# Split high/low down projections for the feed-forward steps outside the scan window, with their operands overlaid on the scan's SBUF buffers

A Trainium2 kernel in raw Bass, reviewed for correctness before it was run.

## The reference

~~~python
import numpy as np
import jax
import jax.numpy as jnp
def _softmax(x, axis=-1):
    return jax.nn.softmax(x, axis=axis)
def _gelu(x):
    return jax.nn.gelu(x, approximate=True)
def _silu(x):
    return jax.nn.silu(x)
def _sigmoid(x):
    return jax.nn.sigmoid(x)
def _layernorm(x, axis=-1, eps=1e-05):
    m = jnp.mean(x, axis=axis, keepdims=True)
    v = jnp.var(x, axis=axis, keepdims=True)
    return (x - m) / jnp.sqrt(v + eps)
def _scatter_add(tgt, idx, src, axis=0):
    return tgt.at[idx].add(src)
def _segment_sum(src, seg, n):
    return jax.ops.segment_sum(src, seg, n)
kernel_name = 'mk_macaron_d1_jaxref_r4_55c593'
def setup_inputs(seed: int=0):
    np.random.seed(seed)
    _w = jnp.asarray
    def _L0_attn_setup():
        import jax, jax.numpy as jnp
        import numpy as np
        B, L, D = (4, 512, 512)
        E, N, DT, DC = (1024, 16, 128, 4)
        EPS = 1e-05
        key = jax.random.key(seed)
        ks = jax.random.split(key, 12)
        s = lambda k, shape, scale: jax.random.normal(k, shape, jnp.float32) * scale
        return {'x': jax.random.normal(ks[0], (B, L, D), jnp.float32), 'norm_w': jnp.ones((D,), jnp.float32), 'W_skip': s(ks[1], (E, D), 0.02), 'W_in': s(ks[2], (E, D), 0.02), 'conv_w': s(ks[3], (E, 1, DC), 0.1), 'conv_b': jnp.zeros((E,), jnp.float32), 'Wd1': s(ks[4], (DT, E), 0.02), 'Wd2': s(ks[5], (E, DT), 0.02), 'bd2': jnp.zeros((E,), jnp.float32), 'WB': s(ks[6], (N, E), 0.02), 'WC': s(ks[7], (N, E), 0.02), 'A_log': s(ks[8], (E, N), 0.5), 'W_D': jnp.ones((E,), jnp.float32), 'W_out': s(ks[9], (D, E), 0.02)}
    _L0_attn_in = _L0_attn_setup()
    def _L0_ffn_setup():
        import jax, jax.numpy as jnp
        import numpy as np
        def _sparsify_2to4(h):
            B, S, I = h.shape
            g = h.reshape(B, S, I // 4, 4)
            a = jnp.abs(g)
            _, idx = jax.lax.top_k(a, 2)
            pos = jnp.arange(4)
            mask = (pos == idx[..., 0:1]) | (pos == idx[..., 1:2])
            return (g * mask.astype(g.dtype)).reshape(B, S, I)
        key = jax.random.key(seed)
        k1, k2, k3, k4 = jax.random.split(key, 4)
        B, S, H, I = (4, 512, 512, 2048)
        x = jax.random.normal(k1, (B, S, H), dtype=jnp.float32)
        w_gate = jax.random.normal(k2, (H, I), dtype=jnp.float32) / np.sqrt(H)
        w_up = jax.random.normal(k3, (H, I), dtype=jnp.float32) / np.sqrt(H)
        w_down = jax.random.normal(k4, (I, H), dtype=jnp.float32) / np.sqrt(I)
        return {'x': x, 'w_gate': w_gate, 'w_up': w_up, 'w_down': w_down}
    _L0_ffn_in = _L0_ffn_setup()
    _d = {'L0_attn_x': _L0_attn_in['x'], 'L0_attn_norm_w': _L0_attn_in['norm_w'], 'L0_attn_W_skip': _L0_attn_in['W_skip'], 'L0_attn_W_in': _L0_attn_in['W_in'], 'L0_attn_conv_w': _L0_attn_in['conv_w'], 'L0_attn_conv_b': _L0_attn_in['conv_b'], 'L0_attn_Wd1': _L0_attn_in['Wd1'], 'L0_attn_Wd2': _L0_attn_in['Wd2'], 'L0_attn_bd2': _L0_attn_in['bd2'], 'L0_attn_WB': _L0_attn_in['WB'], 'L0_attn_WC': _L0_attn_in['WC'], 'L0_attn_A_log': _L0_attn_in['A_log'], 'L0_attn_W_D': _L0_attn_in['W_D'], 'L0_attn_W_out': _L0_attn_in['W_out'], 'L0_ffn_w_gate': _L0_ffn_in['w_gate'], 'L0_ffn_w_up': _L0_ffn_in['w_up'], 'L0_ffn_w_down': _L0_ffn_in['w_down']}
    _x0 = _d['L0_attn_x']
    _d['L0_attn_x'] = jax.random.normal(jax.random.fold_in(jax.random.key(seed), 1), (8, 512, 512), dtype=_x0.dtype)
    del _x0
    return _d
def reference(L0_attn_x, L0_attn_norm_w, L0_attn_W_skip, L0_attn_W_in, L0_attn_conv_w, L0_attn_conv_b, L0_attn_Wd1, L0_attn_Wd2, L0_attn_bd2, L0_attn_WB, L0_attn_WC, L0_attn_A_log, L0_attn_W_D, L0_attn_W_out, L0_ffn_w_gate, L0_ffn_w_up, L0_ffn_w_down):
    def _L0_attn_ref(x, norm_w, W_skip, W_in, conv_w, conv_b, Wd1, Wd2, bd2, WB, WC, A_log, W_D, W_out):
        import jax, jax.numpy as jnp
        import numpy as np
        B, L, D = (4, 512, 512)
        E, N, DT, DC = (1024, 16, 128, 4)
        EPS = 1e-05
        xn = x * jax.lax.rsqrt(jnp.mean(x * x, axis=-1, keepdims=True) + EPS) * norm_w
        skip = xn @ W_skip.T
        u = xn @ W_in.T
        uc = jax.lax.conv_general_dilated(u.transpose(0, 2, 1), conv_w, (1,), [(DC - 1, 0)], dimension_numbers=('NCH', 'OIH', 'NCH'), feature_group_count=E)
        u = jax.nn.silu(uc.transpose(0, 2, 1) + conv_b)
        delta = jax.nn.softplus(u @ Wd1.T @ Wd2.T + bd2)
        Bt = u @ WB.T
        Ct = u @ WC.T
        A = -jnp.exp(A_log)
        def step(h, inps):
            d_l, b_l, c_l, u_l = inps
            h = jnp.exp(d_l[..., None] * A) * h + (d_l * u_l)[..., None] * b_l[:, None, :]
            y_l = jnp.einsum('ben,bn->be', h, c_l)
            return (h, y_l)
        h0 = jnp.zeros((x.shape[0], E, N), u.dtype)
        _, ys = jax.lax.scan(step, h0, (delta.transpose(1, 0, 2), Bt.transpose(1, 0, 2), Ct.transpose(1, 0, 2), u.transpose(1, 0, 2)))
        y = ys.transpose(1, 0, 2)
        y = (y + u * W_D) * jax.nn.silu(skip)
        return y @ W_out.T
    def _L0_ffn_ref(x, w_gate, w_up, w_down):
        import jax, jax.numpy as jnp
        import numpy as np
        def _sparsify_2to4(h):
            B, S, I = h.shape
            g = h.reshape(B, S, I // 4, 4)
            a = jnp.abs(g)
            _, idx = jax.lax.top_k(a, 2)
            pos = jnp.arange(4)
            mask = (pos == idx[..., 0:1]) | (pos == idx[..., 1:2])
            return (g * mask.astype(g.dtype)).reshape(B, S, I)
        h = jax.nn.silu(jnp.einsum('bsh,hi->bsi', x, w_gate)) * jnp.einsum('bsh,hi->bsi', x, w_up)
        h_sparse = _sparsify_2to4(h)
        return jnp.einsum('bsi,ih->bsh', h_sparse, w_down)
    x = L0_attn_x
    x = x + 0.5 * _L0_ffn_ref(_layernorm(x, axis=-1), L0_ffn_w_gate, L0_ffn_w_up, L0_ffn_w_down)
    x = x + _L0_attn_ref(_layernorm(x, axis=-1), L0_attn_norm_w, L0_attn_W_skip, L0_attn_W_in, L0_attn_conv_w, L0_attn_conv_b, L0_attn_Wd1, L0_attn_Wd2, L0_attn_bd2, L0_attn_WB, L0_attn_WC, L0_attn_A_log, L0_attn_W_D, L0_attn_W_out)
    x = x + 0.5 * _L0_ffn_ref(_layernorm(x, axis=-1), L0_ffn_w_gate, L0_ffn_w_up, L0_ffn_w_down)
    return x
_drawn_inputs = setup_inputs
def setup_inputs(seed=0):
    import zlib
    import numpy as np
    out = dict(_drawn_inputs(seed))
    spreads = {'L0_attn_norm_w': (1.0, 0.2),
     'L0_attn_conv_b': (0.0, 0.1),
     'L0_attn_bd2': (0.0, 0.1),
     'L0_attn_W_D': (1.0, 0.2)}
    factors = {}
    for name, (base, spread) in spreads.items():
        noise = np.random.default_rng([zlib.crc32(name.encode()), seed]).standard_normal(out[name].shape)
        drawn = base * np.exp(spread * noise) if base else spread * noise
        out[name] = jnp.asarray(drawn.astype(out[name].dtype))
    for name, factor in factors.items():
        out[name] = (out[name] * factor).astype(out[name].dtype)
    return out
~~~

## The kernel before

This version passed the check below.

Parts that the change does not touch are left out, as marked.

~~~python
import numpy as np
import concourse.bass as bass
from concourse import mybir
from contextlib import ExitStack
B, L, D = 8, 512, 512
E, N, DT, DC = 1024, 16, 128, 4
I = 2048
P = 128
KD = D // P
KE = E // P
HE = KE // 2
CHUNKS = KE // 2
QUADS = I // (4 * P)
STEP = 2 * QUADS
FFN = QUADS * STEP
GROUPS = 2 * N
HALF = N * HE
UNITS = 2 * HALF
RING = 4
BANKS = 2
EXP_LEAD = 1
MAINS = 2
SIDES = 3
SLOTS = 3
RAWS = 8
AHEAD = SLOTS - 1
ROWS = 3
EPS = 1e-05
C_NORM = 0
C_CW = C_NORM + KD
C_CB = C_CW + KE * DC
C_BD = C_CB + KE
C_AL = C_BD + KE
C_WD = C_AL + KE * N
SMALL = C_WD + KE
ORDER = (("G", 0), ("G", 1), ("G", 2), ("G", 3), ("F", 0), ("G", 4), ("F", 1), ("G", 5), ("F", 2), ("G", 6), ("F", 3),
         ("G", 7), ("F", 4), ("F", 5), ("F", 6), ("F", 7))
PRODUCTS = len(ORDER) * FFN
G_HOME = ("g", "r1", "g", "r1", "g", "g", "g", "g")
F_HOME = ("r0", "r1", "r0", "r1", "r0", "r1", "g", "r0")
WIN_TICKS, DOWN_TICKS = (3, 3, 4, 4), (6, 7, 8, 9)
PAUSES = {0: 9, 34: 1, 43: 1, 47: 7, 224: 3, 448: 1, 480: 24}
LAST_TICKS = 12
X1_TICKS = 11
LEAD = 8
STARTS = (67, 131, 191, 253, 310, 363, 407, 454, 511)
SLOW = {"dt": 6, "bc": 6, "dl": 8, "first": 10, "du": 11}
FAST = {"dt": 4, "bc": 4, "dl": 5, "first": 6, "du": 7}
AT_START = {"dt": 6, "bc": 6, "dl": 7, "first": 8, "du": 9}
SPLIT_AT = 10
class Plan:
    def __init__(self):
        self.product_at, self.tick_of = [], {}
        for n in range(PRODUCTS):
            self.product_at += [None] * PAUSES.get(n, 0)
            self.tick_of[n] = len(self.product_at)
            self.product_at.append(n)
        self.product_at += [None] * LAST_TICKS
        self.ticks = len(self.product_at)
        self.jobs_at = [[] for _ in range(self.ticks)]
        self.base = [self.tick_of[STEP * s + STEP - 1] for s in range(PRODUCTS // STEP)]
        self.ffn_start = {self.tick_of[FFN * i]: i for i in range(len(ORDER))}
        self.ffn_of = {key: i for i, key in enumerate(ORDER)}
        self.middle = [(a + b) // 2 for a, b in zip(STARTS, STARTS[1:])]
        self.place_projections()
        norms = [(self.tick_of[FFN * i] - LEAD, kind, b, LEAD) for i, (kind, b) in enumerate(ORDER)]
        norms += [(self.norm_m[b], "M", b, LEAD) for b in range(B)]
        norms.sort()
        for (a, *_, span), (b, *_) in zip(norms, norms[1:]):
            assert a + LEAD <= b, (a, b)
        self.norms = [(kind, b) for _, kind, b, _ in norms]
        self.norm_of = {key: i for i, key in enumerate(self.norms)}
        self.scale_at = {}
        for i, (tick, kind, b, _) in enumerate(norms):
            self.jobs_at[tick].append(("msum", i))
            self.jobs_at[tick + 1].append(("mean", i))
            self.jobs_at[tick + 3].append(("vsum", i))
# ... lines 78 to 185 left out
def gate_of(pair):
    return 4 * (pair // 2) + pair % 2
def share(units, k, parts):
    at = lambda j: units.start + (len(units) * j + parts - 1) // parts
    return range(at(k), at(k + 1))
def build(nc, x_in, ffn_w, down_w, mam_w, out_w, wdt_in, wbc_in, wd2_in, small_in, out):
    f32, r32, bf16 = mybir.dt.float32, mybir.dt.float32r, mybir.dt.bfloat16
    ALU, ACT = mybir.AluOpType, mybir.ActivationFunctionType
    ctx = ExitStack()
    plan = Plan()
    index = plan.index
    with ctx:
        def sb(name, shape, dt=f32):
            return ctx.enter_context(nc.sbuf_tensor(name, shape, dt))
        def pb(name):
            return ctx.enter_context(nc.psum_tensor(name, [P, L], f32))
        bc_dram = nc.dram_tensor("bc_dram", [2, 2 * N, L], f32).ap()
        x1_dram = nc.dram_tensor("x1_dram", [B, P, KD, L], f32).ap()
        skip_dram = nc.dram_tensor("skip_dram", [B, P, KE, L], f32).ap()
        u_dram = nc.dram_tensor("u_dram", [2, P, KE, L], f32).ap()
        mam_dram = nc.dram_tensor("mam_dram", [2, KE, P, KE, P], f32).ap()
        wdt_dram = nc.dram_tensor("wdt_dram", [P, KE, P], f32).ap()
        wout_dram = nc.dram_tensor("wout_dram", [CHUNKS, P, KE, P], f32).ap()
        hl_dram = nc.dram_tensor("hl_dram", [QUADS, 4, 2, P, 2, KD, P], f32).ap()
        wunit = [sb(f"wunit{k}", [P, 2, KD, P], r32) for k in range(SLOTS)]
        wdown = [sb(f"wdown{t}", [P, 4, P]) for t in range(KD)]
# ... lines 212 to 221 left out
        zlo = sb("zlo", [P, KD, L], r32)
        zm = sb("zm", [P, KD, L])
        xhi = sb("xhi", [P, KD, L], r32)
        xlo = sb("xlo", [P, KD, L], r32)
        h = [sb(f"h{k}", [P, 4, L]) for k in range(2)]
        ab = sb("ab", [P, 3, L])
        cmp = sb("cmp", [P, 6, L], bf16)
        signs = sb("signs", [P, 2, P], bf16)
        fold = sb("fold", [P, 2 * N])
        y = sb("y", [P, KE, L])
        delta = sb("delta", [P, KE, L])
        du = sb("du", [P, KE, L])
        Bb = [sb(f"Bb{k}", [P, L]) for k in range(ROWS)]
        Cb = [sb(f"Cb{k}", [P, L]) for k in range(ROWS)]
        db = [sb(f"db{k}", [P, L]) for k in range(RING)]
        pr = [sb(f"pr{k}", [P, L]) for k in range(RING)]
        cv = [sb(f"cv{k}", [P, L]) for k in range(2)]
        skb = sb("skb", [P, L])
        sq = sb("sq", [P, KD, L])
        parts, rt, rs = sq[:, 0, :], sq[:, 1, :], sq[:, 2, :]
        dts = sb("dts", [P, L])
        raw_x = [delta[:, k, :].rearrange("p (k m) -> p k m", k=KD) for k in range(KE)]
        raw = [y[:, k, :].rearrange("p (k m) -> p k m", k=KD) for k in range(RAWS)]
        bcs, bcp = cv[0][0:2 * N, :], cv[1][:]
        halves = (slice(0, HE), slice(HE, KE))
        main = [pb(f"main{k}") for k in range(MAINS)]
        side = [pb(f"side{k}") for k in range(SIDES)]
        mag = pb("mag")
        decay = [pb(f"decay{k}") for k in range(BANKS)]
        sem = {name: ctx.enter_context(nc.semaphore(name)) for name in (
            "product_ready", "side_ready", "gate_read", "up_read", "part_ready",
            "magnitude_ready", "compared",
            "squares_ready", "quarter_ready", "root_ready", "scaled", "high_part_ready", "normed_ready",
            "decay_ready", "input_ready", "state_ready", "weighted_ready", "sum_ready",
            "conv_begun", "conv_step", "u_ready",
            "first_term_ready", "du_ready", "gated_ready",
            "const_ready", "aneg_ready", "high_ready", "split_ready",
            "x_high_ready", "x_low_ready", "mam_high_ready", "mam_split_ready", "mam_stored_0", "mam_stored_1", "mam_copied",
            *(f"mam_raw_{k}" for k in range(KE)),
            "params_loaded", "x_loaded_g", "x_loaded_r1", "x1_stored", "m_loaded", "res_loaded_0", "res_loaded_1", "out_stored",
            "skip_stored", "u_stored_0", "u_stored_1", "u_loaded_0", "u_loaded_1", "u_loaded_2",
            "skip_loaded_0", "skip_loaded_1", "bc_stored",
            *(f"side_read_{k}" for k in range(SIDES)),
            *(f"b_loaded_{k}" for k in range(ROWS)), *(f"c_loaded_{k}" for k in range(ROWS)),
            *(f"unit_loaded_{k}" for k in range(SLOTS)), *(f"raw_loaded_{k}" for k in range(RAWS)),
            *(f"split_stored_{k}" for k in range(SLOTS)), *(f"down_loaded_{t}" for t in range(KD)),
            *(f"mam_loaded_{k}" for k in range(2)))}
        PARAMS, CONSTANTS = 3, 17
        block = ctx.enter_context(nc.Block())
        def wait_job(eng, key):
            eng.wait_ge(sem["side_ready"], index[key] + 1)
        def wait_read(eng, key):
            k = index[key]
            eng.wait_ge(sem[f"side_read_{k % SIDES}"], k // SIDES + 1)
        def conv_of(b, e):
            return cv[e % 2][:] if b else du[:, e, :]
        def split_of(tick):
            w, odd = divmod(tick - SPLIT_AT, 2)
            return None if odd or not 0 <= w < 2 * KE else w
        def gates_in(b, half):
            return halves[0 if b == B - 1 else half]
        def wait_delta(eng, b, half):
            for e in range(HE * half, HE * half + HE):
                wait_read(eng, ("dl", b, e))
        def bank_of(key):
            return side[index[key] % SIDES]
        def read_of(key):
            return sem[f"side_read_{index[key] % SIDES}"]
        def u_stores(b, e):
# ... lines 291 to 294 left out
        def _(sp):
# ... lines 296 to 305 left out
            def load_down(s, t):
                sp.dma_start(wdown[t][:], down_w[s % QUADS, t]).then_inc(sem[f"down_loaded_{t}"], 16)
            def load_mam(g):
                kind, b, *c = plan.mam[g]
# ... lines 310 to 342 left out
            for tick in range(plan.ticks):
# ... lines 344 to 388 left out
                for b in range(B):
                    g_end = plan.end_of("G", b)
                    f_end = plan.end_of("F", b)
                    if tick == g_end:
                        for t in (KD - 2, KD - 1):
                            wait_read(sp, ("down", 4 * plan.ffn_of["G", b] + 3, t))
                        sp.dma_start(x1_dram[b], res[G_HOME[b]][:]).then_inc(sem["x1_stored"], 16)
                    if tick == g_end + 2:
# ... lines 397 to 409 left out
                    if tick == f_end and b == B - 1:
                        for t in range(KD):
                            wait_read(sp, ("down", 4 * plan.ffn_of["F", b] + 3, t))
                            sp.dma_start(out[b][:, t, :], res[F_HOME[b]][:, t, :]).then_inc(sem["out_stored"], 16)
                    elif tick == f_end:
                        for t in (KD - 2, KD - 1):
                            wait_read(sp, ("down", 4 * plan.ffn_of["F", b] + 3, t))
                        sp.dma_start(out[b], res[F_HOME[b]][:]).then_inc(sem["out_stored"], 16)
                    if tick == f_end + 2 and b < 5 and F_HOME[b] == F_HOME[b + (3 if b == 4 else 2)]:
# ... lines 419 to 426 left out
                for b in range(B):
                    if tick == plan.middle[b] + 1:
                        sp.wait_ge(sem["skip_stored"], 16 * KE * (b + 1))
                        sp.wait_ge(sem["decay_ready"], UNITS * b + HALF)
                        sp.dma_start(delta[:, gates_in(b, 0), :], skip_dram[b][:, halves[0], :]).then_inc(sem["skip_loaded_0"], 16)
                    if b == B - 1 and tick == plan.middle[b] + 4:
                        sp.wait_ge(sem["gated_ready"], KE * b + HE)
                        sp.dma_start(delta[:, gates_in(b, 1), :], skip_dram[b][:, halves[1], :]).then_inc(sem["skip_loaded_1"], 16)
                    if b < B - 1 and tick == STARTS[b + 1] + 1:
                        sp.wait_ge(sem["decay_ready"], UNITS * (b + 1))
                        sp.dma_start(delta[:, gates_in(b, 1), :], skip_dram[b][:, halves[1], :]).then_inc(sem["skip_loaded_1"], 16)
                        sp.wait_ge(sem["input_ready"], UNITS * (b + 1))
                        sp.dma_start(du[:, halves[1], :], u_dram[(b + 1) % 2][:, halves[1], :]).then_inc(sem["u_loaded_2"], 16)
                    if b + 1 < B and tick == max(plan.out_at[b, 0] + KD, plan.tick_of_job["in", b + 1, KE - 1] + 6):
                        for k in range(2):
                            sp.wait_ge(sem[f"u_stored_{k}"], 16 * 4 * (b + 1))
                        sp.wait_ge(sem["input_ready"], UNITS * b + HALF)
                        sp.dma_start(du[:, halves[0], :], u_dram[(b + 1) % 2][:, halves[0], :]).then_inc(sem["u_loaded_0"], 16)
                        wait_job(sp, ("out", b, 0, KD - 1))
# ... lines 446 to 450 left out
        def _(pe):
            def product(n):
                i = n // FFN
                if n >= MAINS:
                    pe.wait_ge(sem["up_read" if is_up(n - MAINS) else "gate_read"], pair_of(n - MAINS) + 1)
                if i == 0:
                    pe.wait_ge(sem["split_ready"], n + 1)
                else:
                    pe.wait_ge(sem[f"unit_loaded_{n % SLOTS}"], 16 * ((n - FFN) // SLOTS + 1))
                hi, lo = wunit[n % SLOTS][:, 0], wunit[n % SLOTS][:, 1]
                for k in range(KD):
                    if n % FFN == 0:
                        pe.wait_ge(sem["normed_ready"], KD * i + k + 1)
                    nc.tensor.matmul(main[n % MAINS][:], hi[:, k, :], zhi[:, k, :], start=(k == 0), stop=False)
                    nc.tensor.matmul(main[n % MAINS][:], hi[:, k, :], zlo[:, k, :], start=False, stop=False)
                    mm = nc.tensor.matmul(main[n % MAINS][:], lo[:, k, :], zhi[:, k, :], start=False, stop=(k == KD - 1))
                mm.then_inc(sem["product_ready"], 1)
            def side_bank(key):
                k = index[key]
                if k >= SIDES:
                    pe.wait_ge(sem[f"side_read_{k % SIDES}"], k // SIDES)
                return side[k % SIDES]
            def quarters(key, x):
                bank = side_bank(key)
                for k in range(KD):
                    mm = nc.tensor.matmul(bank[2 * N * k:2 * N * (k + 1), :], ones[:], x[:, k, :], start=True, stop=True)
                    mm.then_inc(sem["quarter_ready" if k < KD - 1 else "side_ready"], 1)
            def sum_x(key):
                kind, b = plan.norms[key[1]]
                if kind == "G":
                    pe.wait_ge(sem[f"x_loaded_{G_HOME[b]}"], 16 * loads_of(G_HOME[b], kind, b))
                if kind == "F":
                    for t in (KD - 2, KD - 1):
                        wait_read(pe, ("out", b, 1, t))
                if kind == "M":
                    if b:
                        pe.wait_ge(sem["m_loaded"], 16 * b)
                    else:
                        for t in (KD - 2, KD - 1):
                            wait_read(pe, ("down", 3, t))
                quarters(key, {"G": res[G_HOME[b]], "F": res[F_HOME[b]], "M": zm if b else res["g"]}[kind])
            def sum_squares(key):
                pe.wait_ge(sem["squares_ready"], key[1] + 1)
                quarters(key, sq)
            def total(key):
                bank = side_bank(key)
                wait_read(pe, ({"mean": "msum", "var": "vsum"}[key[0]], key[1]))
                nc.tensor.matmul(bank[:], pick[:], parts, start=True, stop=True).then_inc(sem["side_ready"], 1)
            def wins(key):
                _, s, j = key
                bank = side_bank(key)
                if j == 0:
                    pe.wait_ge(sem["compared"], 3 * s + 3)
                for k, (c, sign) in enumerate((((0, 0), (1, 0), (3, 0)), ((0, 1), (2, 0), (4, 0)),
                                               ((1, 0), (2, 0), (5, 1)), ((3, 0), (4, 0), (5, 0)))[j]):
                    mm = nc.tensor.matmul(bank[:], signs[:, sign, :], cmp[:, c, :], start=(k == 0), stop=(k == 2))
                mm.then_inc(sem["side_ready"], 1)
            def down(key):
                _, s, t = key
                bank = side_bank(key)
                if t == 0:
                    for j in range(4):
                        wait_read(pe, ("win", s, j))
                pe.wait_ge(sem[f"down_loaded_{t}"], 16 * (s + 1))
                for j in range(4):
                    mm = nc.tensor.matmul(bank[:], wdown[t][:, j, :], h[s % 2][:, j, :], start=(j == 0), stop=(j == 3))
                mm.then_inc(sem["side_ready"], 1)
            def weights(key):
                g = plan.mam_index[key]
                pe.wait_ge(sem[f"mam_loaded_{g % 2}"], 16 * (g // 2 + 1))
                return wmam[g % 2]
            def project(key):
# ... lines 523 to 525 left out
                for k in range(KD):
                    if kind == "in" and e == 0:
                        pe.wait_ge(sem["x_low_ready"], KD * b + k + 1)
                    nc.tensor.matmul(bank[:], w[:, k, :], xhi[:, k, :], start=(k == 0), stop=False)
                    nc.tensor.matmul(bank[:], w[:, k, :], xlo[:, k, :], start=False, stop=False)
                    mm = nc.tensor.matmul(bank[:], w[:, KD + k, :], xhi[:, k, :], start=False, stop=(k == KD - 1))
                mm.then_inc(sem["side_ready"], 1)
            def project_out(key):
                _, b, half, t = key
                bank = side_bank(key)
                for c in range(2):
                    w = weights(("out", b, 2 * half + c))
                    for odd in range(2):
                        e = HE * half + 2 * c + odd
                        pe.wait_ge(sem["gated_ready"], KE * b + e + 1)
                        mm = nc.tensor.matmul(bank[:], w[:, odd * KD + t, :].bitcast(f32), y[:, e, :], start=(c + odd == 0), stop=(c + odd == 2))
                mm.then_inc(sem["side_ready"], 1)
            def u_of(b, e):
                return y[:, e - HE, :] if b and e >= HE else du[:, e, :]
            def wait_u(b, e):
                if b == 0:
                    pe.wait_ge(sem["u_ready"], e + 1)
                elif e % HE == 0:
                    pe.wait_ge(sem[f"u_loaded_{e // HE}"], 16 * b)
            def dt_low(key):
                b = key[1]
                bank = side_bank(key)
                w = weights(("dt", b))
                for e in range(KE):
                    wait_u(b, e)
                    mm = nc.tensor.matmul(bank[:], w[:, e, :].bitcast(f32), u_of(b, e), start=(e == 0), stop=(e == KE - 1))
                mm.then_inc(sem["side_ready"], 1)
            def b_and_c(key):
                b = key[1]
                bank = side_bank(key)
                for e in range(KE):
                    rows = slice(2 * N * (e % 4), 2 * N * (e % 4 + 1))
                    mm = nc.tensor.matmul(bank[rows, :], wbc[:, e, :], u_of(b, e), start=(e < 4), stop=(e >= 4))
                    if KE - 4 <= e < KE - 1:
                        mm.then_inc(sem["part_ready"], 1)
                mm.then_inc(sem["side_ready"], 1)
            def fold_parts(key):
                bank = side_bank(key)
                wait_read(pe, ("bc", key[1]))
                nc.tensor.matmul(bank[0:2 * N, :], fold[:], bcp, start=True, stop=True).then_inc(sem["side_ready"], 1)
            def dt_high(key):
                _, b, e = key
                bank = side_bank(key)
                wait_read(pe, ("dt", b))
                nc.tensor.matmul(bank[:], wd2[:, e * P:(e + 1) * P], dts[:], start=True, stop=True).then_inc(sem["side_ready"], 1)
            def run_side(key):
                kind = key[0]
                if kind == "msum":
                    sum_x(key)
                elif kind == "vsum":
                    sum_squares(key)
                elif kind in ("mean", "var"):
                    total(key)
                elif kind == "win":
                    wins(key)
                elif kind == "down":
                    down(key)
                elif kind in ("in", "skip"):
                    project(key)
                elif kind == "out":
                    project_out(key)
                elif kind == "dt":
                    dt_low(key)
                elif kind == "bc":
                    b_and_c(key)
                elif kind == "fold":
                    fold_parts(key)
                else:
                    dt_high(key)
            pe.wait_ge(sem["params_loaded"], 16 * PARAMS)
            pe.wait_ge(sem["const_ready"], CONSTANTS)
            for tick in range(plan.ticks):
                n = plan.product_at[tick]
# ... lines 604 to 611 left out
        def _(act):
# ... lines 613 to 629 left out
            def load_rows(m):
# ... lines 631 to 633 left out
                if m % GROUPS < 2:
                    act.wait_ge(sem["bc_stored"], 16 * (b + 1))
                act.dma_start(Bb[m % ROWS][:], bc_dram[b % 2][n:n + 1, :].broadcast_to([P, L])).then_inc(sem[f"b_loaded_{m % ROWS}"], 16)
                act.dma_start(Cb[m % ROWS][:], bc_dram[b % 2][N + n:N + n + 1, :].broadcast_to([P, L])).then_inc(sem[f"c_loaded_{m % ROWS}"], 16)
            def silu(pair):
                s, j = divmod(pair, 4)
                act.wait_ge(sem["product_ready"], gate_of(pair) + 1)
                if j == 0 and s >= 2:
                    wait_job(act, ("down", s - 2, KD - 1))
                nc.scalar.activation(h[s % 2][:, j, :], main[gate_of(pair) % MAINS][:], ACT.Silu).then_inc(sem["gate_read"], 1)
            def magnitude(pair):
# ... lines 645 to 654 left out
            def split_high(n):
                act.wait_ge(sem[f"raw_loaded_{n % RAWS}"], 16 * (n // RAWS + 1))
                if n >= SLOTS:
                    act.wait_ge(sem["product_ready"], n - SLOTS + 1)
                    act.wait_ge(sem[f"split_stored_{n % SLOTS}"], 16 * (n // SLOTS))
                nc.scalar.activation(wunit[n % SLOTS][:, 0], raw[n % RAWS], ACT.Copy).then_inc(sem["high_ready"], 1)
            def input_high(i):
                act.wait_ge(sem["scaled"], plan.norm_of[ORDER[i]] + 1)
                if i:
                    act.wait_ge(sem["product_ready"], FFN * i)
                for k in range(KD):
                    nc.scalar.activation(zhi[:, k, :], zm[:, k, :], ACT.Copy).then_inc(sem["high_part_ready"], 1)
            def split_mam_high(w):
                act.wait_ge(sem[f"mam_raw_{w % KE}"], 16 * (w // KE + 1))
                if w >= 2:
                    act.wait_ge(sem[f"mam_stored_{w % 2}"], 16 * (w // 2))
                nc.scalar.activation(wmam[w % 2][:, 0:KD, :], raw_x[w % KE], ACT.Copy).then_inc(sem["mam_high_ready"], 1)
            def x_high(b):
                act.wait_ge(sem["scaled"], plan.norm_of["M", b] + 1)
                if b:
                    wait_job(act, ("skip", b - 1, KE - 1))
                for k in range(KD):
                    nc.scalar.activation(xhi[:, k, :], zm[:, k, :], ACT.Copy).then_inc(sem["x_high_ready"], 1)
            def copy_quarters(key):
                kind, i = key
                wait_job(act, key)
                act.wait_ge(sem["quarter_ready"], (KD - 1) * (2 * i + (kind == "vsum") + 1))
                if kind == "msum" and i:
                    act.wait_ge(sem["scaled"], i)
                nc.scalar.activation(parts, bank_of(key)[:], ACT.Copy).then_inc(read_of(key), 1)
            def squares(i):
                wait_read(act, ("mean", i))
                nc.scalar.activation(sq[:], zm[:], ACT.Square).then_inc(sem["squares_ready"], 1)
            def root(key):
                i = key[1]
                double = plan.norms[i][0] == "M"
# ... lines 691 to 714 left out
            def copy_dt(key):
                wait_job(act, key)
                nc.scalar.activation(dts[:], bank_of(key)[:], ACT.Copy).then_inc(read_of(key), 1)
            def copy_parts(key):
                b = key[1]
                wait_job(act, key)
                act.wait_ge(sem["part_ready"], 3 * (b + 1))
                nc.scalar.activation(bcp, bank_of(key)[:], ACT.Copy).then_inc(read_of(key), 1)
            def copy_bc(key):
                wait_job(act, key)
                nc.scalar.activation(bcs, bank_of(key)[0:2 * N, :], ACT.Copy).then_inc(read_of(key), 1)
            def copy_delta(key):
                _, b, e = key
# ... lines 728 to 749 left out
            act.wait_ge(sem["aneg_ready"], 1)
            nc.scalar.mul(aneg[:], aneg[:], -1.0).then_inc(sem["aneg_ready"], 1)
            act.wait_ge(sem["aneg_ready"], 2)
            for n in range(AHEAD):
                split_high(n)
            last = None
            for tick in range(plan.ticks):
                units = plan.units_at[tick]
                n = plan.product_at[tick]
                done = plan.product_at[tick - 1] if tick else None
                jobs = plan.jobs_at[tick - 1] if tick else []
                if tick == STARTS[0]:
                    for m in range(2):
                        load_rows(m)
                for key in jobs:
                    if key[0] in ("msum", "vsum"):
                        copy_quarters(key)
                if done is not None and done % 4 == 1:
                    silu(pair_of(done) - 1)
                    silu(pair_of(done))
                upto(share(units, 0, 4).stop)
                if last is not None and is_up(last):
                    magnitude(pair_of(last))
                last = done
                if tick in plan.ffn_start:
                    input_high(plan.ffn_start[tick])
                if tick in plan.split_x_at:
                    x_high(plan.split_x_at[tick])
                if n is not None and n + AHEAD < FFN:
                    split_high(n + AHEAD)
                if split_of(tick) is not None:
                    split_mam_high(split_of(tick))
                upto(share(units, 1, 4).stop)
                for key in jobs:
                    if key[0] == "in":
                        first_tap(key)
                    if key[0] == "skip":
                        silu_skip(key)
                    if key[0] == "dt":
                        copy_dt(key)
                    if key[0] == "bc":
                        copy_parts(key)
                    if key[0] == "fold":
                        copy_bc(key)
                    if key[0] == "dl":
# ... lines 795 to 810 left out
        def _(dve):
            def centre(key):
# ... lines 813 to 817 left out
                nc.vector.tensor_tensor(zm[:], x[:],
                                        bank_of(key)[:].unsqueeze(1).broadcast_to([P, KD, L]), ALU.subtract).then_inc(read_of(key), 1)
            def scale(i):
                dve.wait_ge(sem["root_ready"], i + 1)
# ... lines 822 to 828 left out
            def input_low(i):
                for k in range(KD):
                    dve.wait_ge(sem["high_part_ready"], KD * i + k + 1)
                    nc.vector.tensor_tensor(zlo[:, k, :], zm[:, k, :], zhi[:, k, :], ALU.subtract).then_inc(sem["normed_ready"], 1)
            def x_low(b):
                for k in range(KD):
                    dve.wait_ge(sem["x_high_ready"], KD * b + k + 1)
                    nc.vector.tensor_tensor(xlo[:, k, :], zm[:, k, :], xhi[:, k, :], ALU.subtract).then_inc(sem["x_low_ready"], 1)
            def split_mam_low(w):
                dve.wait_ge(sem["mam_high_ready"], w + 1)
                nc.vector.tensor_tensor(wmam[w % 2][:, KD:KE, :], raw_x[w % KE], wmam[w % 2][:, 0:KD, :],
                                        ALU.subtract).then_inc(sem["mam_split_ready"], 1)
            def split_low(n):
                dve.wait_ge(sem["high_ready"], n + 1)
                nc.vector.tensor_tensor(wunit[n % SLOTS][:, 1], raw[n % RAWS], wunit[n % SLOTS][:, 0],
                                        ALU.subtract).then_inc(sem["split_ready"], 1)
            def multiply(pair):
                s, j = divmod(pair, 4)
# ... lines 847 to 850 left out
            def compare(pair):
# ... lines 852 to 854 left out
                if j == 1 and s:
                    wait_job(dve, ("win", s - 1, 3))
                nc.vector.tensor_tensor(cmp[:, first:first + j, :], ab[:, 0:j, :], mag[:].unsqueeze(1).broadcast_to([P, j, L]),
                                        ALU.is_ge).then_inc(sem["compared"], 1)
# ... lines 859 to 864 left out
            def add_down(key):
# ... lines 866 to 869 left out
                if s % QUADS:
                    wait_read(dve, ("down", s - 1, t))
                nc.vector.scalar_tensor_tensor(x[:, t, :], bank_of(key)[:], 0.5, x[:, t, :], ALU.mult, ALU.add).then_inc(read_of(key), 1)
            def add_out(key):
# ... lines 874 to 881 left out
            def scan(u):
                dve.wait_ge(sem["decay_ready"], u + 1)
                dve.wait_ge(sem["input_ready"], u + 1)
                nc.vector.tensor_tensor_scan(decay[u % BANKS][:], decay[u % BANKS][:], db[u % RING][:], 0.0, ALU.mult,
                                             ALU.add).then_inc(sem["state_ready"], 1)
            def times_c(u):
                m = u // HE
                if u % HE == 0:
                    dve.wait_ge(sem[f"c_loaded_{m % ROWS}"], 16 * (m // ROWS + 1))
                dve.wait_ge(sem["state_ready"], u + 1)
                if u >= RING:
                    dve.wait_ge(sem["sum_ready"], u - RING + 1)
                nc.vector.tensor_tensor(pr[u % RING][:], decay[u % BANKS][:], Cb[m % ROWS][:], ALU.mult).then_inc(sem["weighted_ready"], 1)
            def begin(units):
                for u in units:
# ... lines 897 to 912 left out
            def gate(b, half):
                dve.wait_ge(sem["sum_ready"], UNITS * b + HALF * (half + 1))
                dve.wait_ge(sem[f"skip_loaded_{half}"], 16 * (b + 1))
                for k in range(HE):
# ... lines 917 to 982 left out
        def _(pool):
            def scan_input(u):
# ... lines 985 to 987 left out
                if v == 0:
                    pool.wait_ge(sem["du_ready"], 2 * b + half + 1)
                if u % HE == 0:
                    pool.wait_ge(sem[f"b_loaded_{m % ROWS}"], 16 * (m // ROWS + 1))
                if u >= RING:
                    pool.wait_ge(sem["state_ready"], u - RING + 1)
                nc.gpsimd.tensor_tensor(db[u % RING][:], du[:, e, :], Bb[m % ROWS][:], ALU.mult).then_inc(sem["input_ready"], 1)
            def sum_states(u):
                b, v = divmod(u, UNITS)
                half, v = divmod(v, HALF)
                e = HE * half + v % HE
                if v == 0:
                    pool.wait_ge(sem["first_term_ready"], HE * (2 * b + half + 1))
                pool.wait_ge(sem["weighted_ready"], u + 1)
                if v >= HE:
                    pool.wait_ge(sem["sum_ready"], u - HE + 1)
                nc.gpsimd.tensor_tensor(y[:, e, :], y[:, e, :], pr[u % RING][:], ALU.add).then_inc(sem["sum_ready"], 1)
            nc.gpsimd.memset(ones[:], 1.0 / D).then_inc(sem["const_ready"], 1)
            nc.gpsimd.memset(pick[:], 0.0).then_inc(sem["const_ready"], 1)
            pool.wait_ge(sem["const_ready"], 2)
            for k in range(4):
                nc.gpsimd.memset(pick[2 * N * k:2 * N * k + 1, :], 1.0).then_inc(sem["const_ready"], 1)
            pool.wait_ge(sem["const_ready"], 6)
            nc.gpsimd.memset(eps[:, 0:1], EPS).then_inc(sem["const_ready"], 1)
            nc.gpsimd.memset(eps[:, 1:2], EPS * EPS).then_inc(sem["const_ready"], 1)
            for k, sign in enumerate((1.0, -1.0)):
                nc.gpsimd.memset(signs[:, k, :], sign).then_inc(sem["const_ready"], 1)
                pool.wait_ge(sem["const_ready"], 2 * k + 9)
                nc.gpsimd.affine_select(signs[:, k, :], signs[:, k, :], pattern=[[-1, P]], compare_op=ALU.is_equal, fill=0.0, base=0,
                                        channel_multiplier=1).then_inc(sem["const_ready"], 1)
            nc.gpsimd.memset(fold[:], 0.0).then_inc(sem["const_ready"], 1)
            for k in range(4):
                pool.wait_ge(sem["const_ready"], 13 + k)
                nc.gpsimd.affine_select(fold[:], fold[:], pattern=[[-1, 2 * N]], compare_op=ALU.not_equal, fill=1.0, base=-2 * N * k,
                                        channel_multiplier=1).then_inc(sem["const_ready"], 1)
            for tick in range(plan.ticks):
                for u in plan.units_at[tick]:
                    scan_input(u)
                    if u >= RING:
                        sum_states(u - RING)
                if tick == STARTS[B] - 1:
                    for u in range(B * UNITS - RING, B * UNITS):
                        sum_states(u)
def _tiles(v):
    return v.reshape(-1, P).T
def kernel(L0_attn_x, L0_attn_norm_w, L0_attn_W_skip, L0_attn_W_in, L0_attn_conv_w, L0_attn_conv_b, L0_attn_Wd1,
           L0_attn_Wd2, L0_attn_bd2, L0_attn_WB, L0_attn_WC, L0_attn_A_log, L0_attn_W_D, L0_attn_W_out,
           L0_ffn_w_gate, L0_ffn_w_up, L0_ffn_w_down):
    import concourse.bacc as bacc
# ... lines 1037 to 1054 left out
    args = {k: nc.dram_tensor(k + "_dram", v.shape, mybir.dt.from_np(v.dtype), kind="ExternalInput").ap()
            for k, v in arrays.items()}
    out = nc.dram_tensor("out_dram", (B, P, KD, L), mybir.dt.float32, kind="ExternalOutput").ap()
# ... lines 1058 to 1062 left out
~~~

## The change

The down projection of each feed-forward step ran as plain fp32 matmuls. For the nine steps in `EDGE`, which fall before the scans start or after they end, the change splits both operands into a float32r high part and a float32r remainder and sums three products, as the gate and up projections already do. ScalarE makes the high parts and GpSimd, idle outside the scans, makes the remainders. No SBUF is added: `hhi`, `hlo` and `wparts` sit on the bytes of `scan_in`, `scan_out` and `scan_rows`, with waits handing the memory over at both ends of the scan window.

~~~diff
--- before.py
+++ after.py
@@ -41,8 +41,10 @@
 WIN_TICKS, DOWN_TICKS = (3, 3, 4, 4), (6, 7, 8, 9)
 PAUSES = {0: 9, 34: 1, 43: 1, 47: 7, 224: 3, 448: 1, 480: 24}
 LAST_TICKS = 12
 X1_TICKS = 11
+EDGE = (0, 1, 2, 3, 4, 60, 61, 62, 63)
+AHEAD_OF_SCANS = 5
 LEAD = 8
 STARTS = (67, 131, 191, 253, 310, 363, 407, 454, 511)
 SLOW = {"dt": 6, "bc": 6, "dl": 8, "first": 10, "du": 11}
 FAST = {"dt": 4, "bc": 4, "dl": 5, "first": 6, "du": 7}
@@ -61,8 +63,9 @@
         self.base = [self.tick_of[STEP * s + STEP - 1] for s in range(PRODUCTS // STEP)]
         self.ffn_start = {self.tick_of[FFN * i]: i for i in range(len(ORDER))}
         self.ffn_of = {key: i for i, key in enumerate(ORDER)}
         self.middle = [(a + b) // 2 for a, b in zip(STARTS, STARTS[1:])]
+        assert self.base[EDGE[AHEAD_OF_SCANS - 1]] + DOWN_TICKS[-1] < STARTS[0] and self.base[EDGE[AHEAD_OF_SCANS]] > STARTS[B]
         self.place_projections()
         norms = [(self.tick_of[FFN * i] - LEAD, kind, b, LEAD) for i, (kind, b) in enumerate(ORDER)]
         norms += [(self.norm_m[b], "M", b, LEAD) for b in range(B)]
         norms.sort()
@@ -194,9 +197,11 @@
     ctx = ExitStack()
     plan = Plan()
     index = plan.index
     with ctx:
+        base_of = {}
         def sb(name, shape, dt=f32):
+            base_of[name] = nc.sbuf_base
             return ctx.enter_context(nc.sbuf_tensor(name, shape, dt))
         def pb(name):
             return ctx.enter_context(nc.psum_tensor(name, [P, L], f32))
         bc_dram = nc.dram_tensor("bc_dram", [2, 2 * N, L], f32).ap()
@@ -230,19 +235,25 @@
         fold = sb("fold", [P, 2 * N])
         y = sb("y", [P, KE, L])
         delta = sb("delta", [P, KE, L])
         du = sb("du", [P, KE, L])
-        Bb = [sb(f"Bb{k}", [P, L]) for k in range(ROWS)]
-        Cb = [sb(f"Cb{k}", [P, L]) for k in range(ROWS)]
-        db = [sb(f"db{k}", [P, L]) for k in range(RING)]
-        pr = [sb(f"pr{k}", [P, L]) for k in range(RING)]
+        scan_rows = sb("scan_rows", [P, 2 * ROWS, L])
+        Bb = [scan_rows[:, 2 * k, :] for k in range(ROWS)]
+        Cb = [scan_rows[:, 2 * k + 1, :] for k in range(ROWS)]
+        scan_in = sb("scan_in", [P, RING, L])
+        scan_out = sb("scan_out", [P, RING, L])
+        db = [scan_in[:, k, :] for k in range(RING)]
+        pr = [scan_out[:, k, :] for k in range(RING)]
         cv = [sb(f"cv{k}", [P, L]) for k in range(2)]
         skb = sb("skb", [P, L])
         sq = sb("sq", [P, KD, L])
         parts, rt, rs = sq[:, 0, :], sq[:, 1, :], sq[:, 2, :]
         dts = sb("dts", [P, L])
         raw_x = [delta[:, k, :].rearrange("p (k m) -> p k m", k=KD) for k in range(KE)]
         raw = [y[:, k, :].rearrange("p (k m) -> p k m", k=KD) for k in range(RAWS)]
+        hhi = nc.alloc_sbuf_tensor_at("hhi", [P, 4, L], r32, offset=base_of["scan_in"])
+        hlo = nc.alloc_sbuf_tensor_at("hlo", [P, 4, L], r32, offset=base_of["scan_out"])
+        wparts = [nc.alloc_sbuf_tensor_at(f"wparts{k}", [P, 2, 4, P], r32, offset=base_of["scan_rows"] + k * 2 * L * 4) for k in range(ROWS)]
         bcs, bcp = cv[0][0:2 * N, :], cv[1][:]
         halves = (slice(0, HE), slice(HE, KE))
         main = [pb(f"main{k}") for k in range(MAINS)]
         side = [pb(f"side{k}") for k in range(SIDES)]
@@ -250,8 +261,9 @@
         decay = [pb(f"decay{k}") for k in range(BANKS)]
         sem = {name: ctx.enter_context(nc.semaphore(name)) for name in (
             "product_ready", "side_ready", "gate_read", "up_read", "part_ready",
             "magnitude_ready", "compared",
+            "member_high_ready", "member_split_ready", "down_high_ready", "down_split_ready",
             "squares_ready", "quarter_ready", "root_ready", "scaled", "high_part_ready", "normed_ready",
             "decay_ready", "input_ready", "state_ready", "weighted_ready", "sum_ready",
             "conv_begun", "conv_step", "u_ready",
             "first_term_ready", "du_ready", "gated_ready",
@@ -269,13 +281,21 @@
         PARAMS, CONSTANTS = 3, 17
         block = ctx.enter_context(nc.Block())
         def wait_job(eng, key):
             eng.wait_ge(sem["side_ready"], index[key] + 1)
+        def wait_selected(eng, s, j):
+            wait_read(eng, ("win", s, j))
         def wait_read(eng, key):
             k = index[key]
             eng.wait_ge(sem[f"side_read_{k % SIDES}"], k // SIDES + 1)
         def conv_of(b, e):
             return cv[e % 2][:] if b else du[:, e, :]
+        def last_down(i):
+            return ("down", EDGE[i], KD - 1)
+        def edge_weights(tick):
+            return [(i, t) for i, s in enumerate(EDGE) for t in range(KD) if plan.base[s] + DOWN_TICKS[t] - 2 == tick]
+        def edge_members(tick):
+            return [(i, j) for i, s in enumerate(EDGE) for j in range(4) if plan.base[s] + WIN_TICKS[j] + 1 == tick]
         def split_of(tick):
             w, odd = divmod(tick - SPLIT_AT, 2)
             return None if odd or not 0 <= w < 2 * KE else w
         def gates_in(b, half):
@@ -504,8 +524,24 @@
                 for k, (c, sign) in enumerate((((0, 0), (1, 0), (3, 0)), ((0, 1), (2, 0), (4, 0)),
                                                ((1, 0), (2, 0), (5, 1)), ((3, 0), (4, 0), (5, 0)))[j]):
                     mm = nc.tensor.matmul(bank[:], signs[:, sign, :], cmp[:, c, :], start=(k == 0), stop=(k == 2))
                 mm.then_inc(sem["side_ready"], 1)
+            def down_at_edge(key):
+                _, s, t = key
+                i = EDGE.index(s)
+                bank = side_bank(key)
+                pe.wait_ge(sem["down_split_ready"], KD * i + t + 1)
+                w = wparts[(KD * i + t) % ROWS]
+                for j in range(4):
+                    if t == 0:
+                        pe.wait_ge(sem["member_high_ready"], 4 * i + j + 1)
+                    nc.tensor.matmul(bank[:], w[:, 0, j, :], hhi[:, j, :], start=(j == 0), stop=False)
+                    nc.tensor.matmul(bank[:], w[:, 1, j, :], hhi[:, j, :], start=False, stop=False)
+                for j in range(4):
+                    if t == 0:
+                        pe.wait_ge(sem["member_split_ready"], 4 * i + j + 1)
+                    mm = nc.tensor.matmul(bank[:], w[:, 0, j, :], hlo[:, j, :], start=False, stop=(j == 3))
+                mm.then_inc(sem["side_ready"], 1)
             def down(key):
                 _, s, t = key
                 bank = side_bank(key)
                 if t == 0:
@@ -582,8 +618,10 @@
                 elif kind in ("mean", "var"):
                     total(key)
                 elif kind == "win":
                     wins(key)
+                elif kind == "down" and key[1] in EDGE:
+                    down_at_edge(key)
                 elif kind == "down":
                     down(key)
                 elif kind in ("in", "skip"):
                     project(key)
@@ -674,8 +712,25 @@
                 if b:
                     wait_job(act, ("skip", b - 1, KE - 1))
                 for k in range(KD):
                     nc.scalar.activation(xhi[:, k, :], zm[:, k, :], ACT.Copy).then_inc(sem["x_high_ready"], 1)
+            def member_high(i, j):
+                s = EDGE[i]
+                if i:
+                    wait_job(act, last_down(i - 1))
+                if i == AHEAD_OF_SCANS:
+                    act.wait_ge(sem["state_ready"], B * UNITS)
+                    act.wait_ge(sem["sum_ready"], B * UNITS)
+                wait_selected(act, s, j)
+                nc.scalar.activation(hhi[:, j, :], h[s % 2][:, j, :], ACT.Copy).then_inc(sem["member_high_ready"], 1)
+            def down_high(i, t):
+                q = KD * i + t
+                act.wait_ge(sem[f"down_loaded_{t}"], 16 * (EDGE[i] + 1))
+                if q >= ROWS:
+                    wait_job(act, ("down", EDGE[(q - ROWS) // KD], (q - ROWS) % KD))
+                if i == AHEAD_OF_SCANS:
+                    act.wait_ge(sem["sum_ready"], B * UNITS)
+                nc.scalar.activation(wparts[q % ROWS][:, 0], wdown[t][:], ACT.Copy).then_inc(sem["down_high_ready"], 1)
             def copy_quarters(key):
                 kind, i = key
                 wait_job(act, key)
                 act.wait_ge(sem["quarter_ready"], (KD - 1) * (2 * i + (kind == "vsum") + 1))
@@ -758,8 +813,9 @@
                 n = plan.product_at[tick]
                 done = plan.product_at[tick - 1] if tick else None
                 jobs = plan.jobs_at[tick - 1] if tick else []
                 if tick == STARTS[0]:
+                    wait_job(act, last_down(AHEAD_OF_SCANS - 1))
                     for m in range(2):
                         load_rows(m)
                 for key in jobs:
                     if key[0] in ("msum", "vsum"):
@@ -778,8 +834,12 @@
                 if n is not None and n + AHEAD < FFN:
                     split_high(n + AHEAD)
                 if split_of(tick) is not None:
                     split_mam_high(split_of(tick))
+                for i, j in edge_members(tick):
+                    member_high(i, j)
+                for i, t in edge_weights(tick):
+                    down_high(i, t)
                 upto(share(units, 1, 4).stop)
                 for key in jobs:
                     if key[0] == "in":
                         first_tap(key)
@@ -1001,8 +1061,15 @@
                 pool.wait_ge(sem["weighted_ready"], u + 1)
                 if v >= HE:
                     pool.wait_ge(sem["sum_ready"], u - HE + 1)
                 nc.gpsimd.tensor_tensor(y[:, e, :], y[:, e, :], pr[u % RING][:], ALU.add).then_inc(sem["sum_ready"], 1)
+            def member_low(i, j):
+                pool.wait_ge(sem["member_high_ready"], 4 * i + j + 1)
+                nc.gpsimd.tensor_tensor(hlo[:, j, :], h[EDGE[i] % 2][:, j, :], hhi[:, j, :], ALU.subtract).then_inc(sem["member_split_ready"], 1)
+            def down_low(i, t):
+                w = wparts[(KD * i + t) % ROWS]
+                pool.wait_ge(sem["down_high_ready"], KD * i + t + 1)
+                nc.gpsimd.tensor_tensor(w[:, 1], wdown[t][:], w[:, 0], ALU.subtract).then_inc(sem["down_split_ready"], 1)
             nc.gpsimd.memset(ones[:], 1.0 / D).then_inc(sem["const_ready"], 1)
             nc.gpsimd.memset(pick[:], 0.0).then_inc(sem["const_ready"], 1)
             pool.wait_ge(sem["const_ready"], 2)
             for k in range(4):
@@ -1020,8 +1087,14 @@
                 pool.wait_ge(sem["const_ready"], 13 + k)
                 nc.gpsimd.affine_select(fold[:], fold[:], pattern=[[-1, 2 * N]], compare_op=ALU.not_equal, fill=1.0, base=-2 * N * k,
                                         channel_multiplier=1).then_inc(sem["const_ready"], 1)
             for tick in range(plan.ticks):
+                if tick == STARTS[0]:
+                    wait_job(pool, last_down(AHEAD_OF_SCANS - 1))
+                for i, j in edge_members(tick):
+                    member_low(i, j)
+                for i, t in edge_weights(tick):
+                    down_low(i, t)
                 for u in plan.units_at[tick]:
                     scan_input(u)
                     if u >= RING:
                         sum_states(u - RING)
~~~

## The check

The check is the build for the chip, then a run in the instruction-level simulator with its race detector on. The run must end, and the outputs must be finite and agree with the reference within bounds. The ways it can end:

A. it passes
B. a data race: two accesses to the same memory (SBUF, PSUM or DRAM) that nothing orders, a PSUM bank conflict among them
C. a semaphore race: a wait that different increments can meet, or an increment or clear that is not ordered with a wait and can change what the wait sees
D. deadlock or hang: instructions wait on each other for ever, whether the build finds the cycle, the simulator stops, or the run times out
E. NaN or inf turns up in an output or on the way
F. wrong values: finite, but they differ from the reference by more than the check allows
G. a read of memory that was never written or still holds another tile's data, or an access out of bounds
H. the build refuses the kernel: no space, an operand or instruction that the hardware rules do not allow, or a check of the builder such as low-precision accumulation
I. the chip stops the program with an error

## The review, before the run

**Overlay geometry.** `scan_rows` is 6·512·4 = 12 KiB per partition. Each `wparts` is 2·4·128·4 = 4 KiB at `k * 2 * L * 4`, so slot k covers exactly `Bb[k]` and `Cb[k]`. `hhi` and `hlo` are 8 KiB each, equal to `scan_in` and `scan_out`. `base_of` reads `nc.sbuf_base` just before each allocation. The preceding visible tensors are multiples of 128 bytes, so alignment padding is unlikely. That `sbuf_base` is the running pointer, and that `alloc_sbuf_tensor_at` allows overlap, cannot be seen here.

**Window.** With the pauses, `base` of steps 0–4 is 16, 24, 32, 40, 49, and step 60 is at 533. The last early down is at tick 58 < 67, and 533 > 511. The assert agrees.

**Handover into the scans.** ACT waits on `last_down(AHEAD_OF_SCANS - 1)` before `load_rows`. Pool waits on the same job before its first `scan_input`. DVE first writes `pr` after `scan` waited on `input_ready`, which follows Pool's wait. All three areas are ordered after the last PE read.

**Handover out.** For i = 5, `member_high` waits for `state_ready` and `sum_ready` at `B * UNITS` = 1024, and `down_high` waits for `sum_ready`. The last sum implies every `times_c`, hence every scan, every `scan_input` and every row load. Pool's later writes follow through `member_high_ready` and `down_high_ready`.

**Reuse within the window.**
- `hhi`: ACT waits on `last_down(i - 1)`; `hlo` inherits that through `member_high_ready`.
- `wparts`: q takes slot q % 3, and ACT waits for the PE job of q − 3.
- `wdown[t]`: now read by ACT and Pool. PE's down waits on `down_split_ready`, so completion of that job, the natural guard for the next load, covers both reads.
- `h`: `silu` of step s+2 waits on `("down", s - 2, KD - 1)` in its own numbering. That down has waited on all four `member_split_ready` counts, so ACT and Pool reads are finished.

**Counts.** Members come at base+4 (j = 0, 1) and base+5 (j = 2, 3); weights at base+4 to base+7. ACT and Pool use the same order, so `4 * i + j + 1` and `KD * i + t + 1` name the right increments. Each new semaphore has one incrementing engine.

**Deadlock.** ACT now waits on a DVE select inside its tick, so DVE must not first need something ACT issues later in that tick. `silu`, `magnitude`, `input_high`, `split_high` and `split_mam_high` all precede `member_high`. The later `root`, which DVE's `scale` needs, is the risk.
- Norm G1 starts at 33, so its root falls near 38; members are at 36 and 37.
- Norm M0 needs down (3, 3) at tick 49, so it starts near 50 and its root falls near 55; members are at 53 and 54. `STARTS[0]` = 67 fits 50 + `LEAD` + 9.
- The late steps run after the last norm, at 518–526.

`down_high(i, 3)` at base+7 waits for PE's down t = 0 at base+6, which needs only ACT work up to base+5. There is no cycle.

**PE and PSUM.** One group per bank: `start` at the first product, `stop` at the last `hlo` product, nothing between. Side-bank order and reads are unchanged. Pool touches only SBUF, as the Trainium skill's PSUM page demands. Pool's reads are partition-local or follow another engine's semaphore, so the core-skew warning on its GPSIMD page does not bite.

**Numerics.** Only low × low is dropped, as in `product`. All bytes of `hhi`, `hlo` and `wparts` are written before PE reads them.

**Least trusted.** The fixed-address allocation from `nc.sbuf_base`, then GpSimd writing float32r, which only ACT and DVE compute visibly did before. After those comes the tight tick spacing around M0, because the DVE loop and `load_down` placement are not shown.

A 79%, B 4%, C 1%, D 6%, E 1%, F 3%, G 1%, H 5%, I 0%

Forecast: A.

## The result

The version passed the check. It also gave the right result on a Trainium2 chip.

## Which parts matter

Each of these was run through the same check:

- the change without its part at lines 782 to 1024 (from `upto(share(units, 1, 4).stop)`) of the kernel before: deadlocked ("DeadlockException: Deadlock detected! / simulate(): machine quiescent with 8 timeline(s) still parked — deadlock: /   core 0 I-16494: parked on SemWait { wait: SyncWait { sync_type: semaphore, id: 100, ant_name: Some("product_ready"), wait_mode: sem_ge_imm, wait_value: Some(15), wait_reg: None }, receive_overhead_ns: 4 }")

## Why

**What the left-out run decides.** By the diff's line counts, lines 782 to 1024 cover three insertions. They are the ACT calls to `member_high` and `down_high`, the Pool functions `member_low` and `down_low`, and Pool's calls with its `wait_job`. Without them nothing raises `down_split_ready`, but PE still has `pe.wait_ge(sem["down_split_ready"], KD * i + t + 1)`.

The first such job is `("down", 0, 0)`. `base[0]` is tick 16, because product 7 follows a pause of 9, so the job belongs to tick 16 + 6 = 22, which is also the tick of product 13. Product 14 comes in tick 23, later on PE. If product 13 is issued before the side job, 14 increments of `product_ready` are the most that can arrive.

The quoted wait is for 15. One visible wait has that value: `split_high(17)` on ACT, `n - SLOTS + 1` = 15, reached in tick 24. PE stops at the job in tick 22, so ACT waits for PE, and PE waits for an increment that no code makes. The message names no engine and lists one of eight parked timelines. `multiply` on DVE, partly left out, could also hold this wait.

**Handover into the scans.** The last early job is `("down", 4, 3)`, q = 19, slot 1. At `STARTS[0]` ACT loads rows 0 and 1, and row 1 covers that slot. `wait_job(act, last_down(AHEAD_OF_SCANS - 1))` stands before the loop over `load_rows`. Pool has the same wait before its first `scan_input` writes `db`. DVE writes `pr` only after `state_ready`, which follows `input_ready`. Without the ACT wait, the order of a row DMA and PE's read of `wparts[1]` would rest on ACT's other waits, the `bc_stored` wait in `load_rows` among them, and the store behind it and the place of the `fold` job are not printed (not run).

**Handover out.** `UNITS` is 2·16·4 = 128, so `B * UNITS` is 1024, the last count of `sum_ready`. That sum follows `weighted_ready`, which follows `state_ready`. It therefore closes every use of `scan_in`, `scan_out` and `scan_rows`. Pool's remainders follow through `member_high_ready` and `down_high_ready`. The data gives the same order a second time: step 60 belongs to `("F", 7)`, whose norm waits for the `out` jobs of batch 7, and `gate(7, 1)` already waits for `sum_ready` at 1024. A lower threshold here need not open a race (not run).

**Three slots for four weights.** `down_high` waits for the PE job of q − 3 before it writes slot q % 3. For t = 3 this is the t = 0 job, due at base + 6, and ACT reaches the wait at base + 7. The new waits in that job name ACT work up to base + 5, so they close no cycle with this one.

**`hhi`, `hlo` and `h`.** ACT waits on `last_down(i - 1)` before it overwrites `hhi`; Pool's `hlo` follows. PE's t = 0 job waits for all four members. The existing `wait_job(act, ("down", s - 2, KD - 1))` in `silu` therefore also covers the new ACT and Pool reads of `h`.

**Numbers.** Each `down_at_edge` job is one group in its side bank, with `start` on the first product and `stop` on the last `hlo` product. Of the four products, low × low is left out, as in `product`. The check and the chip both gave the right result.

**Not settled.** No run removes a handover wait, the q − 3 wait or the `last_down(i - 1)` wait on its own; the run above also lacks Pool's handover wait, but the missing increments stop it first. That `nc.sbuf_base` equals each tensor's address is supported only by the passing result. The slack around the first `"M"` norm and the placement of `load_down` stand in lines not printed. No timing is shown.

## On a chip

The simulator pass alone leaves open whether GpSimd's writes into float32r tiles carry the same values on the chip; nothing shown describes that write, and the right result on a Trainium2 chip answers it for this kernel. The Trainium skill's "GPSIMD Engine Reference" warns that consecutive Pool instructions do not order the Q7 cores against each other. The code stays clear of that in the new work, since each new Pool instruction waits on ACT's semaphore and takes all its inputs from other engines or from DMA.

## The review in hindsight

The forecast was right. The step that decided it was tracing each overlaid area at both ends of the window: "All three areas are ordered after the last PE read" on the way in, and "The last sum implies every `times_c`, hence every scan, every `scan_input` and every row load" on the way out. Both rest on printed lines, and both agree with the pass.

The deadlock section worked with ticks rather than with a general impression. It found that the t = 3 weight needs the t = 0 job one tick earlier and that no cycle closes. Its 6% for D was fair while `root`, the DVE loop and the load placement were out of sight.

The address question was named as least trusted, which was proportionate. The code reads `nc.sbuf_base` just before each allocation, and nothing printed shows that this equals the tensor's address. The `wdown` guard was called "natural" without a printed line, but the last paragraph says that `load_down` placement is not shown. No real flaw is visible.

## What to carry to other kernels

When new buffers are laid over old ones, list, for each engine and DMA, the last access to the old data and the first write of the new, and the reverse at the other end, and find the wait that orders each pair. When a consumer moves to a new semaphore, check that every producer call is in place: here the run without them deadlocked. The message may name a semaphore downstream of the one that is never raised, so place the waits in program order before blaming the printed one.
